# A change to a kernel

A Trainium2 kernel in raw Bass. Each change is traced through the code before it is run; then its result is given, and at the end why.

## The inputs

From the reference program:

~~~python
kernel_name = 'mk_flamingo_gated_d2_seqx_r8_421dc9'
~~~

The reference program's inputs, by name, type and shape:

~~~text
x: float32 [4, 256, 256]
ctx_1024: float32 [4, 256, 128]
mask_BxS2_bf1: bool [4, 256]
g_xattn: float32 [2]
g_ffn: float32 [2]
L0_xattn_in_proj_w: float32 [256, 128]
L0_xattn_conv_w: float32 [256, 1, 4]
L0_xattn_conv_b: float32 [256]
L0_xattn_x_proj_w: float32 [40, 256]
L0_xattn_dt_proj_w: float32 [256, 8]
L0_xattn_dt_proj_b: float32 [256]
L0_xattn_A_log: float32 [256, 16]
L0_xattn_D: float32 [256]
L0_ffn_gate_w: float32 [64, 256]
L0_ffn_wg: float32 [64, 256, 96]
L0_ffn_wu: float32 [64, 256, 96]
L0_ffn_wd: float32 [64, 96, 256]
L1_xattn_Wq: float32 [256, 2048]
L1_xattn_Wk: float32 [128, 1024]
L1_xattn_Wv: float32 [128, 1024]
L1_xattn_Wo: float32 [2048, 256]
L1_ffn_w1: float32 [1024, 256]
L1_ffn_b1: float32 [1024]
L1_ffn_ln_g: float32 [1024]
L1_ffn_ln_b: float32 [1024]
L1_ffn_w2: float32 [256, 1024]
L1_ffn_b2: float32 [256]
~~~

## The kernel

This version passes the check below. Parts that the changes do not touch are left out, as marked.

~~~python
from contextlib import ExitStack
import concourse.bass as bass
from concourse import mybir
ALU = mybir.AluOpType
ACT = mybir.ActivationFunctionType
AX = mybir.AxisListType
F32 = mybir.dt.float32
F32R = mybir.dt.float32r
BF16 = mybir.dt.bfloat16
I32 = mybir.dt.int32
U32 = mybir.dt.uint32
U8 = mybir.dt.uint8
P = 128
class Chain:
    def __init__(self, engine, sem):
        self.engine, self.sem, self.base, self.n = engine, sem, 0, 0
# ... lines 17 to 19 left out
    def wait(self, back=0):
# ... lines 21 to 24 left out
B, L, H, DM = 4, 256, 256, 128
NT = B * L // P
NS, NCONV, DTR = 16, 4, 8
DT = H // P
E, K, CAP, I = 64, 8, 64, 96
SLOTS = E * CAP
NH, NKV, DH = 16, 8, 128
# ... lines 32 to 39 left out
PAD = NCONV - 1
MASKED = -1e30
def build_program(nc, t, out):
    with ExitStack() as ctx:
        mamba_scope = ExitStack()
        def sb(name, shape, dt=F32, scope=ctx):
            return scope.enter_context(nc.sbuf_tensor(name, shape, dt))
        def sem(name):
            return ctx.enter_context(nc.semaphore(name))
        ps = ctx.enter_context(nc.psum_tensor("ps", [P, 8, 512], F32))
# ... lines 50 to 55 left out
        before = sb("before", [P, P], BF16)
# ... lines 57 to 59 left out
        ctxT = sb("ctxT", [P, B, PAD + L])
# ... lines 61 to 70 left out
        mbias = sb("mbias", [P, B, L], BF16)
# ... lines 72 to 75 left out
        def msb(name, shape, dt=F32):
            return sb(name, shape, dt, mamba_scope)
# ... lines 78 to 84 left out
        u = msb("u", [P, DT, B * L])
        dtv = msb("dtv", [P, DT, B * L])
        du = msb("du", [P, DT, B * L])
        sz = msb("sz", [P, NT, L])
        nmr = msb("nmr", [P, NT])
        split = msb("split", [P, B * L], BF16)
# ... lines 91 to 110 left out
        hot = msb("hot", [P, 4, K, E])
# ... lines 112 to 115 left out
        mk8 = msb("mk8", [P, B, L], U8)
        gw_nat = msb("gw_nat", [E, H])
        win = msb("win", [P, DT, DM])
        xpw = msb("xpw", [DTR + 2 * NS, H])
        xpT = msb("xpT", [P, DT, P])
        dtwT = msb("dtwT", [P, H])
        wink = msb("wink", [P, DT, NCONV, DM])
        zeros = msb("zeros", [P, 8 * H])
        winT = msb("winT", [P, DT, NCONV, P])
        rest = msb("rest", [P, B * L])
        dtlow = msb("dtlow", [P, B * L])
# ... lines 127 to 133 stand in the diff
        wscale = sb("wscale", [P, 2])
        ebuf = sb("ebuf", [P, 8 * H])
        xe = ebuf[:, 0:4 * H].rearrange("p (a h) -> p a h", a=4)
        xeT = ebuf[:, 4 * H:6 * H].rearrange("p (a b c) -> p a b c", a=2, b=2)
        eo = xn[:, 4:8, :]
        sg = sb("sg", [P, 2, I])
        hg = sb("hg", [P, 2, I])
        hT = sb("hT", [I, 2, P])
        prep_scope = ExitStack()
        def psb(name, shape, dt=F32):
            return sb(name, shape, dt, prep_scope)
        wq = psb("wq", [P, 2, NH * DH])
        wkv = psb("wkv", [P, 2, NKV * DH])
# ... lines 147 to 150 left out
        wqT = psb("wqT", [P, 2, 2, L])
        wkT, wvT = (v[:].rearrange("p a b -> p (a b)").bitcast(F32).rearrange("p (g d) -> p g d", g=NKV)
# ... lines 153 to 158 left out
        def gate_up_weights(slot):
            return wgu[:, slot] if slot < RING else wgu_last[:]
        def down_weights(slot):
            return wdn[:, slot] if slot < RING else wdn_last[:]
        G = sb("G", [P, 2, K, H])
        xb = ebuf[:, 0:2 * H].rearrange("p (a h) -> p a h", a=2)
        mb = sb("mb", [P, L], BF16)
        spare = sb("spare", [P, 2])
        spare_pool = sb("spare_pool", [P, 2])
        spare_act = sb("spare_act", [P, 2])
        idx_b = sb("idx_b", [P, 2 * K], I32)
# ... lines 170 to 178 stand in the diff
        psum_ = sb("psum_", [P, 2, 2])
# ... lines 180 to 186 stand in the diff
        lng, lnb, b1v = (flat_a[:, k * FI:(k + 1) * FI] for k in (2, 3, 4))
        b2v = flat_b[:, 0:H]
        xq = flat_b[:, H:2 * H].bitcast(BF16)
        xqT = flat_b[:, 2 * H:3 * H].bitcast(BF16)
        hq = flat_b[:, 3 * H:7 * H].bitcast(BF16)
        hqT = flat_b[:, 7 * H:11 * H].bitcast(BF16)
        yb = flat_b[:, 11 * H:13 * H].rearrange("p (a n) -> p a n", a=2)
        hmid = [G[:, k, 0:FI // H, :].rearrange("p a h -> p (a h)") for k in range(2)]
        scratch = [G[:, k, FI // H:2 * FI // H, :].rearrange("p a h -> p (a h)") for k in range(2)] + \
            [v[:].rearrange("p a b l -> p (a b l)") for v in (pr, pn)]
# ... lines 197 to 208 left out
        d_zero, d_kv, d_qo, d_ffn = sem("d_zero"), sem("d_kv"), sem("d_qo"), sem("d_ffn")
# ... lines 210 to 225 left out
        da_ready, pool_dbu, dve_dbu = sem("da_ready"), sem("pool_dbu"), sem("dve_dbu")
        scanned, hc_ready, y_added = sem("scanned"), sem("hc_ready"), sem("y_added")
# ... lines 228 to 235 left out
        d_eo = [sem(f"d_eo{k}") for k in range(4)]
        kvT_in_psum, kvT_ready = sem("kvT_in_psum"), sem("kvT_ready")
        wqT_in_psum, wqT_ready = sem("wqT_in_psum"), sem("wqT_ready")
        mn_done, mn_hi, mn_ready = sem("mn_done"), sem("mn_hi"), sem("mn_ready")
        wabs_ready, wsum_done, wtern_ready = sem("wabs_ready"), sem("wsum_done"), sem("wtern_ready")
        wternT_in_psum, wternT_ready, mask_ready = sem("wternT_in_psum"), sem("wternT_ready"), sem("mask_ready")
        xeT_in_psum, xeT_ready, gu_done = sem("xeT_in_psum"), sem("xeT_ready"), sem("gu_done")
        sg_ready, hg_ready, turned_h = sem("sg_ready"), sem("hg_ready"), sem("turned_h")
        hT_ready, down_done, eo_ready = sem("hT_ready"), sem("down_done"), sem("eo_ready")
        d_gath = [[sem(f"d_gath{cc}{half}") for half in range(2)] for cc in range(2)]
# ... lines 246 to 258 stand in the diff
        f_q, f_qT_in_psum, f_qT, f_h_done = sem("f_q"), sem("f_qT_in_psum"), sem("f_qT"), sem("f_h_done")
        f_h, f_silu, f_hn, f_clip = sem("f_h"), sem("f_silu"), sem("f_hn"), sem("f_clip")
        f_act = sem("f_act")
        f_hq, f_hqT_in_psum, f_hqT, f_y, f_out = (sem("f_hq"), sem("f_hqT_in_psum"), sem("f_hqT"), sem("f_y"),
                                                  sem("f_out"))
        mb_ready = sem("mb_ready")
        f_mean = sem("f_mean")
        f_front, f_back, f_end = sem("f_front"), sem("f_back"), sem("f_end")
        comb_steps, ln_steps, inv_steps = sem("comb_steps"), sem("ln_steps"), sem("inv_steps")
        block = ctx.enter_context(nc.Block())
        def wait_count(engine, s, n):
            if not isinstance(n, int) or n > 0:
                engine.wait_ge(s, n)
        def bank(k):
            return ps[:, k, :]
# ... lines 274 to 276 left out
        def _(sp_):
# ... lines 278 to 298 left out
            def weights(group, slot, wait):
                if wait is not None:
                    sp_.wait_ge(down_done, wait)
                es = slice(group * GROUP, group * GROUP + GROUP) if isinstance(group, int) else \
                    bass.ds(group * GROUP, GROUP)
                done = d_w[slot] if slot < RING else d_ffn
                for k, name in enumerate(("L0_ffn_wg", "L0_ffn_wu")):
# ... lines 306 to 320 left out
            sp_.wait_ge(mn_done, 2 * NKV)
# ... lines 322 to 325 left out
            def rows(p, j, wait):
                if wait is not None:
                    sp_.wait_ge(xeT_in_psum, wait)
                at = slice(P * p, P * p + P) if isinstance(p, int) else bass.ds(P * p, P)
# ... lines 330 to 332 left out
            def feed(r, first, last):
                for j in range(8):
                    if not (last and j >= 4):
                        rows(8 * r + j + 4, j + 4, 8 * r + j + 1)
                    if j % 2 == 0 and not (first and j < 4) and not (last and j >= 2):
# ... lines 338 to 344 left out
            for dst, name in ((b1v, "L1_ffn_b1"), (lng, "L1_ffn_ln_g"), (lnb, "L1_ffn_ln_b"), (b2v, "L1_ffn_b2")):
                dma(dst, t[name].partition_broadcast(P)).then_inc(d_kv, 16)
            out_rows = out.rearrange("b (c p) h -> b p c h", p=P)
            with sp_.Fori(0, B) as b:
                sp_.wait_ge(f_out, b + 1)
                dma(out_rows[bass.ds(b, 1)].rearrange("a p c h -> (a p) c h"), yb).then_inc(d_out, 16)
# ... lines 351 to 355 left out
        def _(pool):
# ... lines 357 to 386 left out
            def scatter(hb, c, k):
                nc.gpsimd.indirect_dma_start(
                    xin, bass.IndirectOffsetOnAxis(ap=idx_s[:, c * K + k:c * K + k + 1], axis=0),
# ... lines 390 to 418 left out
            for c in range(4, NT):
                pool.wait_ge(slots_ready, c + 1)
                for k in range(K):
                    scatter(1, c, k)
            def put(p, j):
                pool.wait_ge(eo_ready, p + 1)
                at = slice(P * p, P * p + P) if isinstance(p, int) else bass.ds(P * p, P)
                pool.dma_start(eout[at], eo[:, j % 4]).then_inc(d_eo[j % 4], 16)
            with pool.Fori(0, NPAIR // 4) as r:
                for j in range(4):
# ... lines 429 to 435 stand in the diff
                    nc.gpsimd.tensor_tensor(spare_pool[:], mhalf[:, 0:2], mhalf[:, 0:2], ALU.mult)
                nc.gpsimd.indirect_dma_start(
                    G[:, cc, k, :], None, eout,
                    bass.IndirectOffsetOnAxis(ap=idx_b[:, cc * K + k:cc * K + k + 1], axis=0),
                    bounds_check=SLOTS, oob_is_err=False).then_inc(d_gath[cc][2 * k // K], 16)
            def root3(b):
                pool.wait_ge(ve3_ready, b + 1)
                nc.gpsimd.tensor_tensor(rstd3[:], ve3[:], mhalf[:, 0:2], ALU.pow)\
                    .then_inc(rstd3_ready, 1)
            def normalise(b, h):
# ... lines 446 to 448 left out
                nc.gpsimd.tensor_tensor(pn[:, h % 2], pr[:, h % 2],
                                        pinv[:, h % 2, :].unsqueeze(2).to_broadcast([P, 2, L]), ALU.mult)\
                    .then_inc(p_ready, 1)
            def root_of(b, which, k):
                src, dst = ((fve, frt), (fms, frm))[k]
                pool.wait_ge(f_var[which], 2 * b + k + 1)
                nc.gpsimd.tensor_tensor(dst[:, which, :], src[:, which, :], mhalf[:, 0:2], ALU.pow)\
# ... lines 456 to 459 left out
            def attend(b, first, last):
                for h in range(NH):
                    if not (first and h == 0):
# ... lines 463 to 485 left out
        def _(act):
            chain = Chain(act, act_steps)
            A = nc.scalar.activation
            act.wait_ge(zeros_ready, 2)
            for k in range(2):
                act.wait_ge(ctxT_in_psum, k + 1)
                A(ctxT[:, 2 * k:2 * k + 2, PAD:], bank(k).rearrange("p (b l) -> p b l", b=2), ACT.Copy)\
                    .then_inc(ctxT_ready, 1)
            for d in range(DT):
                act.wait_ge(winT_in_psum, d + 1)
                A(winT[:, d], bank(2 + d).rearrange("p (k e) -> p k e", k=NCONV), ACT.Copy).then_inc(winT_ready, 1)
            act.wait_ge(d_small, 144)
            for d in range(DT):
                for hb in range(2):
                    act.wait_ge(conv_done, 2 * d + hb + 1)
                    A(u[:, d, 512 * hb:512 * hb + 512], bank(2 * d + hb), ACT.Silu,
# ... lines 502 to 504 left out
            for c in range(NT):
                last = A(sz[:, c, :], x[:, c, :], ACT.Silu, scale=rstd[:, c:c + 1], bias=nmr[:, c:c + 1])
            act.wait_ge(xdbl_done, 2)
            xdbl = ps[:, 4:6, :].rearrange("p a b -> p (a b)")
            for rows in (slice(64, 128), slice(0, 32)):
                A(split[rows, :], xdbl[rows, :], ACT.Copy).then_inc(split_high, 1)
            A(tg[:], gates[:], ACT.Tanh).then_inc(tg_ready, 1)
            A(amat[:], alog[:], ACT.Exp).then_inc(a_exp, 1)
            for d in range(DT):
                act.wait_ge(dtraw_done, 2 * d + 2)
                chain.link(A(sp[2 * d][:], ps[:, 2 * d:2 * d + 2, :].rearrange("p a b -> p (a b)"), ACT.Abs,
                             bias=dtb[:, d:d + 1]))
                A(sp[2 * d + 1][:], sp[2 * d][:], ACT.Exp, scale=-1.0).then_inc(sp_exp, 1)
            for d in range(DT):
                act.wait_ge(sp_u, d + 1)
                A(dtv[:, d], sp[2 * d][:], ACT.Ln).then_inc(sp_ln, 1)
                A((rest, dtlow)[d][:], ps[:, 2 * d:2 * d + 2, :].rearrange("p a b -> p (a b)"), ACT.Relu,
# ... lines 522 to 524 left out
            def decay(hb, m, j):
                i, d = 32 * hb + 4 * m + j, j % 2
                wait_count(act, scanned, i - 1)
                A(bank(d).rearrange("p (b l) -> p b l", b=2)[:, :, 1:],
                  dtv[:, d, 512 * hb:512 * hb + 512].rearrange("p (b l) -> p b l", b=2)[:, :, 1:],
                  ACT.Exp, scale=amat[:, d, bass.ds(2 * m + j // 2, 1)]).then_inc(da_ready, 1)
            def copy_b(hb, m, k):
# ... lines 532 to 536 left out
                A(brow[:, k, :], bank(4 + k), ACT.Copy).then_inc(b_copied, 1)
# ... lines 538 to 542 left out
            for hb in range(2):
# ... lines 544 to 550 left out
                for k in range(2):
                    A(xnT[:, 2 * k:2 * k + 2].rearrange("p a b c -> p (a b c)"), bank(6 + k), ACT.Copy)\
                        .then_inc(xnT_ready, 1)
                act.wait_ge(lsub_ready, hb + 1)
                A(pexp[:], lsub[:], ACT.Exp).then_inc(pexp_ready, 1)
            for k in range(4):
                act.wait_ge(kvT_in_psum, k + 1)
                dst = (wkT, wvT)[k // 2]
                A(dst[:, 4 * (k % 2):4 * (k % 2) + 4, :].rearrange("p a b -> p (a b)"), bank(k), ACT.Copy)\
                    .then_inc(kvT_ready, 1)
            def turned_wq(g):
                act.wait_ge(wqT_in_psum, g + 1)
                if g > 1:
                    act.wait_ge(mn_done, 2 * g - 3)
                A(wqT[:, g % 2].rearrange("p a b -> p (a b)"), bank(4 + g % 2), ACT.Copy).then_inc(wqT_ready, 1)
            turned_wq(0)
# ... lines 567 to 575 stand in the diff
                if not isinstance(p, int) or p > 1:
                    act.wait_ge(gu_done, p - 1)
                A(xeT[:, j % 2].rearrange("p a b -> p (a b)"), bank(j % 2)[:, 0:2 * P], ACT.Copy).then_inc(xeT_ready, 1)
            def gate(p, j):
                act.wait_ge(gu_done, p + 1)
                if not isinstance(p, int) or p > 1:
                    act.wait_ge(hg_ready, p - 1)
                A(sg[:, j % 2, :], ps[:, 2 + j % 2, 0:I], ACT.Silu).then_inc(sg_ready, 1)
            def turned_rows(p, j):
                act.wait_ge(turned_h, p + 1)
                if not isinstance(p, int) or p > 1:
                    act.wait_ge(down_done, p - 1)
                A(hT[:, j % 2, :], ps[0:I, 6 + j % 2, 0:P], ACT.Copy).then_inc(hT_ready, 1)
# ... lines 589 to 597 left out
            with act.Fori(1, NPAIR // 2 - 1) as r:
                for j in range(2):
                    turn(2 * r + j + 2, j)
                    gate(2 * r + j + 1, j + 1)
                    turned_rows(2 * r + j, j)
            gate(NPAIR - 1, 1)
            turned_rows(NPAIR - 2, 0)
            turned_rows(NPAIR - 1, 1)
            for k in range(4):
                act.wait_ge(wternT_in_psum, k + 1)
                dst = w1T[:, k, :] if k < 2 else w2T[:, 4 * k - 8:4 * k - 4, :].rearrange("p a b -> p (a b)")
# ... lines 609 to 615 stand in the diff
            def norm_high(b):
                act.wait_ge(xnT3_in_psum, b + 1)
                A(xnT3[0][:].rearrange("p a b -> p (a b)"), bank(0), ACT.Copy).then_inc(xnT3_hi, 1)
# ... lines 619 to 629 stand in the diff
                wait_count(act, p_ready, i - 1)
                for tt in range(2):
                    last = A(pr[:, h % 2, tt, :], sneg[:, h % 2, tt, :], ACT.Exp, scale=-1.0,
                             bias=smin[:, h % 2, tt:tt + 1], accum_out=psum_[:, h % 2, tt:tt + 1])
                last.then_inc(p_exp, 1)
            def turned_p(b, h):
                i = NH * b + h
# ... lines 637 to 647 stand in the diff
                act.wait_ge(f_qT_in_psum, b + 1)
                A(xqT, bank(0).bitcast(BF16)[:, 0:2 * H], ACT.Copy).then_inc(f_qT, 1)
            def attend(b, first, last):
                for h in range(NH + 3 if last else NH):
                    if h == NH - 2 and not last:
                        norm_high(b + 1)
                    if h == 3 and not first:
                        context_rows_high(b)
                    if not (first and h < 2) and h < NH + 2:
                        turned_p(b, h - 2)
# ... lines 658 to 666 stand in the diff
                        keep_x2(b + 1)
                    if h == NH:
                        turned(0)
                        preload(1, ACT.Silu)
            preload(0, ACT.Exp)
            context_high(0)
# ... lines 673 to 680 stand in the diff
            attend(B - 1, False, True)
            def gelu_silu(b):
                for k in range(2):
                    act.wait_ge(f_h, 2 * b + k + 1)
                    A(hbuf[:, k, :], hbuf[:, k, :], ACT.Silu).then_inc(f_silu, 1)
                for k in range(2):
                    act.wait_ge(f_silu, 2 * b + k + 1)
                    A(hbuf[:, k, :], hbuf[:, k, :], ACT.Gelu, accum_out=fsum[:, k:k + 1]).then_inc(f_act, 1)
                act.wait_ge(f_mean, b + 1)
                for k in range(2):
                    last = A(scratch[k], hbuf[:, k, :], ACT.Square,
                             bias=fmean[:, k:k + 1], accum_out=fdev[:, k:k + 1])
                last.then_inc(f_act, 1)
            def squares(b):
                for k in range(2):
                    act.wait_ge(f_hn, 2 * b + k + 1)
                    A(scratch[2 + k], hbuf[:, k, :], ACT.Square, accum_out=fsq[:, k:k + 1]).then_inc(f_act, 1)
                for k in range(2):
                    act.wait_ge(f_clip, 2 * b + k + 1)
                    A(hq[:, FI * k:FI * k + FI], hbuf[:, k, :], ACT.Copy, bias=-MAGIC).then_inc(f_hq, 1)
                for k in range(2):
                    act.wait_ge(f_hqT_in_psum, 2 * b + k + 1)
                    A(hqT[:, FI * k:FI * k + FI], bank(5 + k).bitcast(BF16), ACT.Copy).then_inc(f_hqT, 1)
# ... lines 704 to 710 left out
        def _(pe):
# ... lines 712 to 722 left out
            for d in range(DT):
                for hb in range(2):
                    pe.wait_ge(ctxT_ready, 2)
                    pe.wait_ge(winT_ready, 2)
                    for k in range(NCONV):
                        last = pe.matmul(bank(2 * d + hb), winT[:, d, k, :], ctxT[:, 2 * hb:2 * hb + 2, k:k + L],
# ... lines 729 to 740 left out
            for hb in range(2):
                for d in range(DT):
                    pe.wait_ge(u_ready, 2 * d + hb + 1)
                    last = pe.matmul(bank(4 + hb), xpT[:, d, :], u[:, d, 512 * hb:512 * hb + 512],
# ... lines 745 to 748 left out
            for d in range(DT):
                for hb in range(2):
                    pe.matmul(bank(2 * d + hb), dtwT[32:32 + DTR, P * d:P * d + P],
# ... lines 752 to 755 left out
            def spread(hb, row, to, s):
                pick = sel[:, bass.ds(row, 1), :].rearrange("p a m -> p (a m)")
                pe.matmul(bank(to), pick, split[:, 512 * hb:512 * hb + 512], start=True, stop=True).then_inc(s, 1)
# ... lines 759 to 765 left out
            def add_states(hb, m, first, last_turn, last_b=False):
                for j in range(4):
                    i = 32 * hb + 4 * m + j
                    pe.wait_ge(hc_ready, i + 1)
                    pe.matmul(bank(2 + j % 2), ident[:], hc[:, j % 2, :], start=(first and j < 2),
# ... lines 771 to 775 left out
            for hb in range(2):
# ... lines 777 to 794 left out
                for b in range(2):
                    for lt in range(2):
                        for d in range(DT):
                            last = pe.transpose(ps[:, 4 + b, H * lt + P * d:H * lt + P * d + P],
                                                yz[:, d, L * b + P * lt:L * b + P * lt + P], ident[:])
# ... lines 800 to 829 left out
            def turn_wq(g):
                if g > 1:
                    pe.wait_ge(wqT_ready, g - 1)
                for hh in range(2):
                    for j in range(2):
                        last = pe.transpose(ps[:, 4 + g % 2, L * hh + P * j:L * hh + P * j + P],
                                            wq[:, j, P * (2 * g + hh):P * (2 * g + hh) + P], ident[:])
                last.then_inc(wqT_in_psum, 1)
            pe.wait_ge(d_qo, 32)
            turn_wq(0)
            pe.wait_ge(kvT_ready, 4)
            for g in range(NKV):
                if g + 1 < NKV:
# ... lines 843 to 856 stand in the diff
                last.then_inc(mn_done, 1)
            def turn_rows(p, j):
                pe.wait_ge(d_xe[j % 4], 16 * (p // 4 + 1) if isinstance(p, int) else 4 * (p - j % 4) + 16)
                if not isinstance(p, int) or p > 1:
                    pe.wait_ge(xeT_ready, p - 1)
                for k in range(2):
                    last = pe.transpose(ps[:, j % 2, P * k:P * k + P], xe[:, j % 4, k::2], ident[:])
                last.then_inc(xeT_in_psum, 1)
            def slot_of(p, j):
                return RING if isinstance(p, int) and p >= NPAIR - 2 else j // 2 % 4
# ... lines 867 to 893 left out
                for e in range(2):
                    last = pe.matmul(ps[CAP * e:CAP * e + CAP, 4 + j % 2, 0:H], hT[:, j % 2, CAP * e:CAP * e + CAP],
                                     down_weights(slot)[0:I, 2 * (j % 2) + e, :], start=True, stop=True)
                last.then_inc(down_done, 1)
            def expert_turn(r, first, last):
                for j in range(8):
                    if not (last and j == 7):
                        turn_rows(8 * r + j + 1, j + 1)
                    gate_up(8 * r + j, j, r)
                    if not (first and j == 0):
# ... lines 904 to 910 stand in the diff
                expert_turn(r, False, False)
            expert_turn(NPAIR // 8 - 1, False, True)
            turn_h(NPAIR - 1, 7)
            down(NPAIR - 2, 6)
            down(NPAIR - 1, 7)
            pe.wait_ge(wabs_ready, 1)
            pe.matmul(ps[:, 3, 0:2], ones[:], wabs[:], start=True, stop=True).then_inc(wsum_done, 1)
            for k in range(4):
                if k % 2 == 0:
                    pe.wait_ge(wtern_ready, k // 2 + 1)
                for j in range(8):
# ... lines 922 to 926 left out
                    last = pe.transpose(bank(4 + k).bitcast(BF16)[:, at:at + P], src, identb[:])
                last.then_inc(wternT_in_psum, 1)
            def mm3(o, lhs, rhs, start, stop):
                pe.matmul(o, lhs[0], rhs[0], start=start, stop=False)
                pe.matmul(o, lhs[0], rhs[1], start=False, stop=False)
                return pe.matmul(o, lhs[1], rhs[0], start=False, stop=stop)
            def turn_xn3(b):
# ... lines 934 to 936 left out
                else:
                    pe.wait_ge(q_ready, NH * b)
                for j in range(2):
                    for cc in range(2):
                        last = pe.transpose(ps[:, 0, L * j + P * cc:L * j + P * cc + P],
                                            xn[:, cc, P * j:P * j + P], ident[:])
                last.then_inc(xnT3_in_psum, 1)
            def queries(b, h):
                i = NH * b + h
                if h % NH == 0:
                    pe.wait_ge(xnT3_ready, b + h // NH + 1)
                wait_count(pe, q_ready, i)
                for j in range(2):
                    last = mm3(ps[:, 0, 0:L], [m[:, h % NH, j, :] for m in mqk],
                               [v[:, j, :] for v in xnT3], j == 0, j == 1)
                last.then_inc(q_done, 1)
            def scores(b, h):
                i = NH * b + h
                pe.wait_ge(q_ready, i + 1)
                if h == 0:
# ... lines 957 to 964 stand in the diff
                pe.wait_ge(p_ready, i + 1)
                wait_count(pe, pT_ready, i - 1)
                for st in range(2):
                    for tt in range(2):
                        last = pe.transpose(ps[:, 3 + h % 2, L * st + P * tt:L * st + P * tt + P],
                                            pn[:, h % 2, tt, P * st:P * st + P], ident[:])
                last.then_inc(pT_in_psum, 1)
            def values(b, h):
                i = NH * b + h
                pe.wait_ge(pT_ready, i + 1)
                if h == 0:
                    pe.wait_ge(rows_ready, b + 1)
                wait_count(pe, o_ready, i)
                for st in range(2):
                    last = pe.matmul(ps[:, 5, 0:L], cS[:, st, :], pT[:, h % 2, st, :], start=(st == 0),
                                     stop=(st == 1))
                last.then_inc(av_done, 1)
            def project(b, h):
                i = NH * b + h
                pe.wait_ge(o_ready, i + 1)
# ... lines 985 to 992 stand in the diff
                for k in range(2):
                    for j in range(2):
                        last = pe.transpose(bank(0).bitcast(BF16)[:, H * k + P * j:H * k + P * j + P],
                                            xq[:, H * k + P * j:H * k + P * j + P], identb[:])
                last.then_inc(f_qT_in_psum, 1)
            def into(b, k):
                if k == 0:
                    pe.wait_ge(f_qT, b + 1)
                for n in range(2):
                    for j in range(2):
                        last = pe.matmul(bank(1 + 2 * k + n), xqT[:, H * k + P * j:H * k + P * j + P],
                                         w1T[:, j, 512 * n:512 * n + 512], start=(j == 0), stop=(j == 1))
                last.then_inc(f_h_done, 1)
            def attend(b, first, last):
                for h in range(NH + 4 if last else NH):
                    if h == NH - 2 and not last:
                        turn_xn3(b + 1)
                    if not (first and h < 2) and h < NH + 2:
# ... lines 1011 to 1013 left out
                    if not (first and h < 3) and h < NH + 3:
# ... lines 1015 to 1017 left out
                    if not (first and h < 4):
# ... lines 1019 to 1033 left out
            def out_of(b):
                for k in range(2):
                    pe.wait_ge(f_hq, 2 * b + k + 1)
                    for j in range(FT):
                        at = FI * k + P * j
                        last = pe.transpose(bank(5 + k).bitcast(BF16)[:, P * j:P * j + P], hq[:, at:at + P], identb[:])
# ... lines 1040 to 1055 left out
        def _(dve):
# ... lines 1057 to 1059 left out
            V.memset(ctxT[:, :, 0:PAD], 0.0).then_inc(zeros_ready, 1)
# ... lines 1061 to 1095 left out
            chain.link(V.tensor_tensor(rest[64:128, :], xdbl[64:128, :], split[64:128, :], ALU.subtract))
            chain.link(V.tensor_copy(split[64:128, :], rest[64:128, :]))
            chain.link(V.tensor_tensor(rest[96:128, :], rest[96:128, :], split[96:128, :], ALU.subtract))
# ... lines 1099 to 1104 left out
            for d in range(DT):
                dve.wait_ge(sp_u, d + 1)
                chain.link(V.scalar_tensor_tensor(sp[2 * d + 1][:], sp[2 * d][:], -1.0, sp[2 * d + 1][:],
                                                  ALU.add, ALU.subtract))
                dve.wait_ge(sp_ln, d + 1)
                chain.link(V.tensor_tensor(dtv[:, d], dtv[:, d], sp[2 * d + 1][:], ALU.subtract))
# ... lines 1111 to 1114 left out
            for k in range(2):
                last = V.memset(bank(k).rearrange("p (b l) -> p b l", b=2)[:, :, 0:1], 0.0)
            last.then_inc(a_ready, 1)
            def drive(m):
                dve.wait_ge(b_copied, 16 + 2 * m + 1)
                dve.wait_ge(scanned, 32 + 4 * m - 3)
                V.tensor_tensor(dbu[:, 0, :], du[:, 0, 512:1024], bank(4), ALU.mult).then_inc(dve_dbu, 1)
            def scan(hb, m, j):
# ... lines 1123 to 1131 left out
                V.tensor_tensor_scan(hst[:, j, :], bank(j % 2), dbu[:, j, :], 0.0, ALU.mult, ALU.add)\
                    .then_inc(scanned, 1)
            def read_out(hb, m, j):
# ... lines 1135 to 1138 left out
                V.tensor_tensor(hc[:, j % 2, :], hst[:, j, :], bank(6 + j // 2), ALU.mult).then_inc(hc_ready, 1)
            def scan_four(hb, m, first, last_turn):
                for j in range(4):
# ... lines 1142 to 1146 left out
                    elif not first:
                        read_out(hb, m - 1, 3)
            for hb in range(2):
# ... lines 1150 to 1158 left out
                for d in range(DT):
                    chain.step(V.scalar_tensor_tensor(yz[:, d, :], u[:, d, 512 * hb:512 * hb + 512],
                                                      dskip[:, d:d + 1], bank(2 + d), ALU.mult, ALU.add))
# ... lines 1162 to 1170 left out
                for b in range(2):
                    part = half[:, 512 * b:512 * b + 512]
                    chain.step(V.scalar_tensor_tensor(part, bank(4 + b), tg[:, 0:1], part, ALU.mult, ALU.add))
# ... lines 1174 to 1185 left out
                for c in range(4 * hb, 4 * hb + 4):
                    V.tensor_scalar(xn[:, c, :], x[:, c, :], mv[:, c, 0:1], rstd[:, c:c + 1],
                                    ALU.subtract, ALU.mult).then_inc(xn_ready, 1)
# ... lines 1189 to 1191 left out
                V.tensor_tensor(lsub[:], logits, nmax[:].unsqueeze(2).to_broadcast([P, 4, E]), ALU.subtract)\
# ... lines 1193 to 1223 left out
                        chain.wait(back=2 if c < 4 else 1 if c < 5 else 0)
                        at = K * (4 * hb + c - 2)
                        V.tensor_copy(idx_s[:, at:at + K], slotk[:, c - 2, :]).then_inc(slots_ready, 1)
                span = slice(4 * K * hb, 4 * K * (hb + 1))
                chain.step(V.tensor_scalar(keep[:], slotk[:], float(SLOTS), None, ALU.is_lt))
                chain.step(V.tensor_scalar(slotg[:], slotk[:], float(SLOTS), None, ALU.min))
                chain.wait()
                chain.step(V.tensor_tensor(keep[:], keep[:], top8[:], ALU.mult))
                V.tensor_copy(idx_g[:, span], slotg[:].rearrange("p c k -> p (c k)"))
                chain.wait()
# ... lines 1234 to 1245 stand in the diff
                    dve.wait_ge(turned_h, p - 1)
                V.tensor_tensor(hg[:, j % 2, :], sg[:, j % 2, :], ps[:, 2 + j % 2, I:2 * I], ALU.mult)\
                    .then_inc(hg_ready, 1)
            def take_out(p, j):
                dve.wait_ge(down_done, p + 1)
                if not isinstance(p, int) or p > 3:
                    dve.wait_ge(d_eo[j % 4], 16 * (p // 4) if isinstance(p, int) else 4 * (p - j % 4))
                V.tensor_copy(eo[:, j % 4, :], ps[:, 4 + j % 2, 0:H]).then_inc(eo_ready, 1)
            gated(0, 0)
            gated(1, 1)
# ... lines 1256 to 1268 left out
            def add_choice(b, cc, k):
                c = 2 * b + cc
                w = wv[:, bass.ds(c * K + k, 1)]
# ... lines 1272 to 1280 left out
            def add_experts(b, cc):
                c = 2 * b + cc
                xc = x[:, bass.ds(c, 1), :].rearrange("p a h -> p (a h)")
# ... lines 1284 to 1297 left out
            def next_indices(b):
                V.tensor_copy(idx_b[:], idx_g[:, bass.ds(2 * b * K, 2 * K)]).then_inc(idx_here, 1)
            def norm3(b):
                dve.wait_ge(rstd3_ready, b + 1)
                if isinstance(b, int) and b == 0:
                    dve.wait_ge(d_scat, 16 * NT * K)
                else:
                    dve.wait_ge(xnT3_in_psum, b)
                for cc in range(2):
                    last = V.tensor_scalar(xn[:, cc, :], xb[:, cc, :], mv[:, cc, 0:1], rstd3[:, cc:cc + 1],
                                           ALU.subtract, ALU.mult)
                last.then_inc(xn3_ready, 1)
            def low(dst, src, hi, s):
                V.tensor_tensor(dst, src, hi.bitcast(F32), ALU.subtract).then_inc(s, 1)
# ... lines 1312 to 1329 stand in the diff
                wait_count(dve, p_exp, i - 1)
                if h == 0:
                    dve.wait_ge(mb_ready, b + 1)
                hold()
                for tt in range(2):
                    last = V.tensor_tensor_reduce(sneg[:, h % 2, tt, :], ps[:, 1 + h % 2, L * tt:L * tt + L], mb[:],
                                                  -(DH ** -0.5), 3e38, ALU.add, ALU.min,
                                                  accum_out=smin[:, h % 2, tt:tt + 1])
                last.then_inc(s_masked, 1)
            def inverse(b, h):
                i = NH * b + h
                dve.wait_ge(p_exp, i + 1)
                wait_count(dve, p_ready, i - 1)
                V.reciprocal(pinv[:, h % 2, :], psum_[:, h % 2, :]).then_inc(inv_steps, 1)
# ... lines 1344 to 1354 stand in the diff
                for tt in range(2):
                    xc = x[:, bass.ds(2 * b + tt, 1), :].rearrange("p a h -> p (a h)")
                    last = V.scalar_tensor_tensor(xc, ps[:, 6 + tt, 0:H], tg[:, 1:2], xc, ALU.mult, ALU.add)
                last.then_inc(x3_ready, 1)
            def steps_of(s, per, b, done=0):
                n = [done]
                def step(ins):
                    n[0] += 1
                    assert n[0] <= per
                    ins.then_inc(s, 1)
# ... lines 1365 to 1377 left out
            def front_stats(b):
                step, sync = steps_of(f_front, 17, b)
                step(V.tensor_copy(xb, x[:, bass.ds(2 * b, 2), :]))
# ... lines 1381 to 1389 left out
            def front_norm(b):
                step, sync = steps_of(f_front, 17, b, 5)
                dve.wait_ge(f_root[0], 2 * b + 1)
                for k in range(2):
                    step(V.tensor_scalar(xn[:, k, :], xb[:, k, :], mv[:, k, 0:1], frt[:, 0, k:k + 1],
                                         ALU.subtract, ALU.mult))
# ... lines 1396 to 1406 left out
            def front_round(b):
# ... lines 1408 to 1413 left out
                step(V.tensor_scalar(flat, flat, MAGIC, 127.0, ALU.subtract, ALU.min))
                sync()
                V.tensor_scalar(xq, flat, -128.0, None, ALU.max).then_inc(f_q, 1)
            def hidden(b, k):
                dve.wait_ge(f_h_done, 2 * b + k + 1)
                wait_count(dve, f_hq, 2 * b - 1 + k if not isinstance(b, int) or b else 0)
                for j in range(2):
                    last = V.scalar_tensor_tensor(hbuf[:, k, 512 * j:512 * j + 512], bank(1 + 2 * k + j),
# ... lines 1422 to 1430 left out
            def attend(b, first, last):
                if not last:
                    next_indices(b + 1)
                for h in range(NH + 3 if last else NH):
                    if h == NH - 2 and not last:
                        norm_low(b + 1)
                    if h == 4 and not first:
                        add_attention(b - 1)
                    if not (first and h < 1) and h < NH + 1:
                        inverse(b, h - 1)
                    if h < NH:
# ... lines 1442 to 1452 stand in the diff
                    if h in (8, 11) and not last:
                        add_experts(b + 1, h // 11)
                    if h == 12 and not last:
                        norm3(b + 1)
                    if last and h == 5:
                        chain.link(V.tensor_scalar(wmean[:], wmean[:], 1.0 / 127.0, None, ALU.mult))
                        dve.wait_ge(xnT3_in_psum, B)
                        front_stats(0)
                    if last and h == 7:
                        front_norm(0)
# ... lines 1463 to 1482 left out
            chain.link(V.tensor_scalar(wmean[:], ps[:, 3, 0:2], 1.0 / (H * FI), 1e-5, ALU.mult, ALU.max))
            chain.link(V.reciprocal(wscale[:], wmean[:]))
            for k, flat in enumerate((w1.rearrange("p a h -> p (a h)"), w2.rearrange("p a b -> p (a b)"))):
                chain.link(V.tensor_scalar(flat, flat, wscale[:, k:k + 1], MAGIC, ALU.mult, ALU.add))
                chain.link(V.tensor_scalar(flat, flat, MAGIC, 1.0, ALU.subtract, ALU.min))
                if k:
                    dve.wait_ge(wternT_in_psum, 2)
                V.tensor_scalar(wtern, flat, -1.0, None, ALU.max).then_inc(wtern_ready, 1)
            for cc in range(2):
                for k in range(K):
# ... lines 1493 to 1502 stand in the diff
            attend(B - 1, False, True)
            dve.wait_ge(x3_ready, B)
            def back(b):
                step, sync = steps_of(f_back, 9, b)
                dve.wait_ge(f_mean, b + 1)
                for k in range(2):
                    step(V.scalar_tensor_tensor(hmid[k], hbuf[:, k, :], fmean[:, k:k + 1], lng,
                                                ALU.add, ALU.mult))
                spread_of(b)
                dve.wait_ge(f_root[1], 2 * b + 1)
# ... lines 1513 to 1530 left out
            def finish(b):
# ... lines 1532 to 1537 left out
                V.scalar_tensor_tensor(yb, yb, tg[:, 3:4], x[:, bass.ds(2 * b, 2), :], ALU.mult, ALU.add)\
                    .then_inc(f_out, 1)
            def turn(b, first):
                front_stats(b + 1)
                if not first:
# ... lines 1543 to 1559 left out
def kernel(**inputs):
# ... lines 1561 to 1565 left out
    for name, value in inputs.items():
# ... lines 1567 to 1571 left out
        tensors[key] = nc.dram_tensor(f"in_{key}", a.shape, mybir.dt.from_np(a.dtype), kind="ExternalInput").ap()
    out = nc.dram_tensor("out_0", (B, L, H), F32, kind="ExternalOutput").ap()
# ... lines 1574 to 1576 left out
~~~

## The check

Each version is built for the chip and then run in the instruction-level simulator with its race detector on. The run must end, and the outputs must be finite and agree with the reference within bounds. A version can fail by a data race, a semaphore race, a deadlock, NaN or inf, wrong values, a read of memory that it has not written, or a refusal by the build. The simulator fills memory that was never written with NaN and refuses most reads of bytes that still belong to an earlier tile.

## Change 1, to the kernel above

~~~diff
--- before.py
+++ after.py
@@ -127,7 +127,8 @@
         sp = [msb(f"sp{k}", [P, B * L]) for k in range(4)]
         mamba_scope.close()
         mqk = [sb(f"mqk{k}", [P, NH, 2, DM], F32R) for k in range(2)]
-        nvo = [sb(f"nvo{k}", [P, NH, H], F32R) for k in range(2)]
+        nvo_both = sb("nvo_both", [P, 2, NH, H])
+        nvo = nvo_both[:, 0]
         w1T = sb("w1T", [P, 2, FI], BF16)
         w2T = sb("w2T", [P, FT, H], BF16)
         wmean = sb("wmean", [P, 2])
@@ -170,9 +171,9 @@
         ve3 = sb("ve3", [P, 2])
         rstd3 = sb("rstd3", [P, 2])
         xnT3 = [sb(f"xnT3_{k}", [P, 2, L], F32R) for k in range(2)]
-        cT = [sb(f"cT{k}", [P, L], F32R) for k in range(2)]
+        cT = sb("cT", [P, L])
         cS = sb("cS", [P, 2, DM])
-        qT = [sb(f"qT{k}", [P, 2, L], F32R) for k in range(2)]
+        qT = sb("qT", [P, 2, L])
         sneg = ebuf[:, 2 * H:6 * H].rearrange("p (a b l) -> p a b l", a=2, b=2)
         smin = sb("smin", [P, 2, 2])
         pr = sb("pr", [P, 2, 2, L])
@@ -180,7 +181,7 @@
         pinv = sb("pinv", [P, 2, 2])
         pn = sb("pn", [P, 2, 2, L])
         pT = sb("pT", [P, 2, 2, L])
-        oT = [sb(f"oT{k}", [P, 2, L], F32R) for k in range(2)]
+        oT = sb("oT", [P, 2, L])
         flat_a = wgu[:].rearrange("p a b c d -> p (a b c d)")
         flat_b = wdn[:].rearrange("p a b c -> p (a b c)")
         hbuf = flat_a[:, 0:2 * FI].rearrange("p (a n) -> p a n", a=2)
@@ -246,13 +247,13 @@
         combined, ve3_ready, rstd3_ready = sem("combined"), sem("ve3_ready"), sem("rstd3_ready")
         xn3_ready, xnT3_in_psum, xnT3_hi, xnT3_ready = (sem("xn3_ready"), sem("xnT3_in_psum"), sem("xnT3_hi"),
                                                         sem("xnT3_ready"))
-        c_hi, c_ready, rows_ready = sem("c_hi"), sem("c_ready"), sem("rows_ready")
+        c_ready, rows_ready = sem("c_ready"), sem("rows_ready")
         idx_here, x2_kept = sem("idx_here"), sem("x2_kept")
-        q_done, q_hi, q_ready = sem("q_done"), sem("q_hi"), sem("q_ready")
+        q_done, q_ready = sem("q_done"), sem("q_ready")
         s_done, s_masked, p_exp, p_inv, p_ready = (sem("s_done"), sem("s_masked"), sem("p_exp"), sem("p_inv"),
                                                    sem("p_ready"))
         pT_in_psum, pT_ready = sem("pT_in_psum"), sem("pT_ready")
-        av_done, o_hi, o_ready, o_added = sem("av_done"), sem("o_hi"), sem("o_ready"), sem("o_added")
+        av_done, o_ready, o_added = sem("av_done"), sem("o_ready"), sem("o_added")
         x3_ready = sem("x3_ready")
         f_var = [sem("f_var0"), sem("f_var1")]
         f_root = [sem("f_root0"), sem("f_root1")]
@@ -429,7 +430,8 @@
                     put(4 * r + j, j)
             for k in range(4):
                 pool.wait_ge(d_eo[k], 16 * (NPAIR // 4))
-            pool.wait_ge(mn_ready, 2 * NKV)
+            pool.wait_ge(mn_ready, NKV)
+            pool.wait_ge(mn_hi, 2 * NKV)
             def gather(b, cc, k):
                 if cc == 0 and k == 0:
                     pool.wait_ge(idx_here, b + 1)
@@ -567,9 +569,9 @@
             for g in range(NKV):
                 if g + 1 < NKV:
                     turned_wq(g + 1)
-                for k, dst in enumerate((mqk, nvo)):
+                for k, dst in enumerate((mqk[0], nvo)):
                     act.wait_ge(mn_done, 2 * g + k + 1)
-                    A(dst[0][:, 2 * g:2 * g + 2].rearrange("p a b c -> p (a b c)" if k == 0 else "p a b -> p (a b)"),
+                    A(dst[:, 2 * g:2 * g + 2].rearrange("p a b c -> p (a b c)" if k == 0 else "p a b -> p (a b)"),
                       bank(6 - 4 * (g % 2) + k), ACT.Copy).then_inc(mn_hi, 1)
             def turn(p, j):
                 act.wait_ge(xeT_in_psum, p + 1)
@@ -609,7 +611,7 @@
                 A(dst, bank(4 + k).bitcast(BF16), ACT.Copy).then_inc(wternT_ready, 1)
             def context_high(b):
                 wait_count(act, s_done, NH * b)
-                A(cT[0][:], ctxT[:, bass.ds(b, 1), PAD:].rearrange("p a l -> p (a l)"), ACT.Copy).then_inc(c_hi, 1)
+                A(cT[:], ctxT[:, bass.ds(b, 1), PAD:].rearrange("p a l -> p (a l)"), ACT.Copy).then_inc(c_ready, 1)
             def context_rows_high(b):
                 wait_count(act, av_done, NH * b)
                 A(cS[:], ctx_tm[:, bass.ds(2 * b, 2), :], ACT.Copy).then_inc(rows_ready, 1)
@@ -619,11 +621,11 @@
             def keep_x2(b):
                 act.wait_ge(combined, 2 * b + 2)
                 A(x[:, bass.ds(2 * b, 2), :], xb, ACT.Copy).then_inc(x2_kept, 1)
-            def q_high(b, h):
+            def turned_q(b, h):
                 i = NH * b + h
                 act.wait_ge(q_done, i + 1)
                 wait_count(act, s_done, i - 1)
-                A(qT[0][:, h % 2], bank(0)[:, 0:L], ACT.Copy).then_inc(q_hi, 1)
+                A(qT[:, h % 2], bank(0)[:, 0:L], ACT.Copy).then_inc(q_ready, 1)
             def exps(b, h):
                 i = NH * b + h
                 act.wait_ge(s_masked, i + 1)
@@ -637,11 +639,11 @@
                 act.wait_ge(pT_in_psum, i + 1)
                 wait_count(act, av_done, i - 1)
                 A(pT[:, h % 2].rearrange("p a b -> p (a b)"), bank(3 + h % 2), ACT.Copy).then_inc(pT_ready, 1)
-            def o_high(b, h):
+            def turned_o(b, h):
                 i = NH * b + h
                 act.wait_ge(av_done, i + 1)
                 wait_count(act, o_added, i - 1)
-                A(oT[0][:, h % 2], bank(5)[:, 0:L], ACT.Copy).then_inc(o_hi, 1)
+                A(oT[:, h % 2], bank(5)[:, 0:L], ACT.Copy).then_inc(o_ready, 1)
             def preload(at, function):
                 A(spare_act[:, at:at + 1], mhalf[:, 0:1], function)
             def turned(b):
@@ -658,9 +660,9 @@
                     if h == NH - 1 and not last:
                         context_high(b + 1)
                     if not (first and h < 3):
-                        o_high(b, h - 3)
+                        turned_o(b, h - 3)
                     if not (last and h + 2 >= NH):
-                        q_high(b, h + 2)
+                        turned_q(b, h + 2)
                     if h < NH:
                         exps(b, h)
                     if h == 12 and not last:
@@ -673,8 +675,8 @@
             context_rows_high(0)
             norm_high(0)
             keep_x2(0)
-            q_high(0, 0)
-            q_high(0, 1)
+            turned_q(0, 0)
+            turned_q(0, 1)
             attend(0, True, False)
             with act.Fori(1, B - 1) as b:
                 attend(b, False, False)
@@ -843,14 +845,14 @@
                     turn_wq(g + 1)
                 pe.wait_ge(wqT_ready, g + 1)
                 if g > 1:
-                    pe.wait_ge(mn_ready, 2 * g - 3)
+                    pe.wait_ge(mn_ready, g - 1)
                 for hh in range(2):
                     for j in range(2):
                         last = pe.matmul(ps[:, 6 - 4 * (g % 2), L * hh + P * j:L * hh + P * j + P],
                                          wqT[:, g % 2, hh, P * j:P * j + P], wkT[:, g, :], start=True, stop=True)
                 last.then_inc(mn_done, 1)
                 if g > 1:
-                    pe.wait_ge(mn_ready, 2 * g - 2)
+                    pe.wait_ge(mn_hi, 2 * g - 2)
                 for hh in range(2):
                     last = pe.matmul(ps[:, 7 - 4 * (g % 2), L * hh:L * hh + L], wvT[:, g, :], wo[:, 2 * g + hh, :],
                                      start=True, stop=True)
@@ -904,7 +906,8 @@
                         turn_h(8 * r + j - 1, (j - 1) % 8)
                     if not (first and j < 2):
                         down(8 * r + j - 2, (j - 2) % 8)
-            pe.wait_ge(mn_ready, 2 * NKV)
+            pe.wait_ge(mn_ready, NKV)
+            pe.wait_ge(mn_hi, 2 * NKV)
             turn_rows(0, 0)
             expert_turn(0, True, False)
             with pe.Fori(1, NPAIR // 8 - 1) as r:
@@ -957,8 +960,8 @@
                     pe.wait_ge(c_ready, b + 1)
                 wait_count(pe, s_masked, i - 1)
                 for tt in range(2):
-                    last = mm3(ps[:, 1 + h % 2, L * tt:L * tt + L],
-                               [q[:, h % 2, P * tt:P * tt + P] for q in qT], [v[:] for v in cT], True, True)
+                    last = pe.matmul(ps[:, 1 + h % 2, L * tt:L * tt + L], qT[:, h % 2, P * tt:P * tt + P], cT[:],
+                                     start=True, stop=True)
                 last.then_inc(s_done, 1)
             def turn_p(b, h):
                 i = NH * b + h
@@ -985,8 +988,8 @@
                 if h == 0:
                     wait_count(pe, x3_ready, b)
                 for tt in range(2):
-                    last = mm3(ps[:, 6 + tt, 0:H], [v[:, h % 2, P * tt:P * tt + P] for v in oT],
-                               [n[:, h % NH, :] for n in nvo], h % NH == 0, h % NH == NH - 1)
+                    last = pe.matmul(ps[:, 6 + tt, 0:H], oT[:, h % 2, P * tt:P * tt + P], nvo[:, h % NH, :],
+                                     start=(h % NH == 0), stop=(h % NH == NH - 1))
                 last.then_inc(o_added, 1)
             def turn_in(b):
                 pe.wait_ge(f_q, b + 1)
@@ -1234,12 +1237,10 @@
                 V.tensor_tensor(wv[:, span].rearrange("p (c k) -> p c k", c=4), keep[:],
                                 wsum[:].unsqueeze(2).to_broadcast([P, 4, K]), ALU.mult).then_inc(idx_ready, 1)
             for g in range(NKV):
-                for k, dst in enumerate((mqk, nvo)):
-                    dve.wait_ge(mn_hi, 2 * g + k + 1)
-                    shape = "p a b c -> p (a b c)" if k == 0 else "p a b -> p (a b)"
-                    V.tensor_tensor(dst[1][:, 2 * g:2 * g + 2].rearrange(shape), bank(6 - 4 * (g % 2) + k),
-                                    dst[0][:, 2 * g:2 * g + 2].rearrange(shape).bitcast(F32), ALU.subtract)\
-                        .then_inc(mn_ready, 1)
+                dve.wait_ge(mn_hi, 2 * g + 1)
+                V.tensor_tensor(mqk[1][:, 2 * g:2 * g + 2].rearrange("p a b c -> p (a b c)"), bank(6 - 4 * (g % 2)),
+                                mqk[0][:, 2 * g:2 * g + 2].rearrange("p a b c -> p (a b c)").bitcast(F32),
+                                ALU.subtract).then_inc(mn_ready, 1)
             def gated(p, j):
                 dve.wait_ge(sg_ready, p + 1)
                 if not isinstance(p, int) or p > 1:
@@ -1312,18 +1313,10 @@
             def batch_mask(b):
                 wait_count(dve, s_masked, NH * b)
                 V.tensor_copy(mb[:], mbias[:, bass.ds(b, 1), :].rearrange("p a l -> p (a l)")).then_inc(mb_ready, 1)
-            def context_low(b):
-                dve.wait_ge(c_hi, b + 1)
-                low(cT[1][:], ctxT[:, bass.ds(b, 1), PAD:].rearrange("p a l -> p (a l)"), cT[0][:], c_ready)
             def norm_low(b):
                 dve.wait_ge(xnT3_hi, b + 1)
                 low(xnT3[1][:].rearrange("p a b -> p (a b)"), bank(0), xnT3[0][:].rearrange("p a b -> p (a b)"),
                     xnT3_ready)
-            def q_low(b, h):
-                i = NH * b + h
-                dve.wait_ge(q_hi, i + 1)
-                wait_count(dve, s_done, i - 1)
-                low(qT[1][:, h % 2], bank(0)[:, 0:L], qT[0][:, h % 2], q_ready)
             def masked(b, h):
                 i = NH * b + h
                 dve.wait_ge(s_done, i + 1)
@@ -1344,11 +1337,6 @@
                 dve.wait_ge(inv_steps, i + 1)
                 V.tensor_scalar(pinv[:, h % 2, :], pinv[:, h % 2, :], alive[:, bass.ds(b + h // NH, 1)], None,
                                 ALU.mult).then_inc(p_inv, 1)
-            def o_low(b, h):
-                i = NH * b + h
-                dve.wait_ge(o_hi, i + 1)
-                wait_count(dve, o_added, i - 1)
-                low(oT[1][:, h % 2], bank(5)[:, 0:L], oT[0][:, h % 2], o_ready)
             def add_attention(b):
                 dve.wait_ge(o_added, NH * b + NH)
                 dve.wait_ge(x2_kept, b + 1)
@@ -1442,11 +1430,6 @@
                         masked(b, h)
                     if h == NH - 1 and not last:
                         batch_mask(b + 1)
-                        context_low(b + 1)
-                    if not (first and h < 3):
-                        o_low(b, h - 3)
-                    if not (last and h + 2 >= NH):
-                        q_low(b, h + 2)
                     if 4 <= h < 12 and not last:
                         for k in range(2):
                             add_choice(b + 1, h // 4 - 1, 2 * (h % 4) + k)
@@ -1493,10 +1476,7 @@
                     add_choice(0, cc, k)
                 add_experts(0, cc)
             norm3(0)
-            context_low(0)
             norm_low(0)
-            q_low(0, 0)
-            q_low(0, 1)
             attend(0, True, False)
             with dve.Fori(1, B - 1) as b:
                 attend(b, False, False)
~~~

### Trace

1. Hunks in order.
- `nvo` pair of F32R tensors becomes `nvo_both` [P,2,NH,H] F32, with `nvo = nvo_both[:, 0]`.
- `cT`, `qT`, `oT` become single F32 tensors.
- `c_hi`, `q_hi`, `o_hi` are removed.
- Pool end-of-prep wait becomes `mn_ready` NKV plus `mn_hi` 2*NKV.
- ACT prep copies write `mqk[0]` and `nvo`, banks 6/7 and 2/3.
- `context_high`, `turned_q`, `turned_o` now increment `c_ready`, `q_ready`, `o_ready`; their call sites are renamed.
- PE prep waits become `mn_ready` g-1 and `mn_hi` 2g-2; the PE wait before the experts matches Pool's.
- `scores` and `project` become single matmuls.
- DVE prep subtracts only for `mqk[1]`.
- `context_low`, `q_low`, `o_low` and their calls are removed.

2. Space and addresses. Two nvo tensors of 16 KiB become one of 32 KiB, so the next tensor starts at the same offset. `cT` loses 1 KiB, `qT` 2 KiB, `oT` 2 KiB, so tensors opened later (`cS`, `pr`, `pn`, `pT`) move down by up to 5 KiB. Could one now cover a prep tensor still being read? Those tensors are first written in the attention phase, after the expert phase. PE enters the experts after `mn_ready` >= 8 and `mn_hi` >= 16, and attention semaphores descend from that work. The prep reads behind those counts precede it. The lines between the printed allocations are left out.

3. Prep counts. ACT gives `mn_hi` 2 per g; DVE gives `mn_ready` 1 per g, after `dve.wait_ge(mn_hi, 2 * g + 1)`.
- For g=0 and g=1, PE has no wait, and banks 6,7 then 2,3 are fresh.
- For g=2, PE waits `mn_ready` >= 1 before rewriting bank 6: DVE's subtract for g=0 is done, and it itself waited for ACT's copy. Before bank 7 it waits `mn_hi` >= 2, which is ACT's `nvo` copy for g=0, now the only reader of bank 7.
- For g=7, `mn_ready` >= 6 is g=5's subtract, and `mn_hi` >= 12 is g=5's second copy.
- End totals are 8 and 16; the final waits ask for exactly those. Each semaphore has one incrementing engine, so no count can be met by a foreign increment.

4. Can DVE leave prep too early? It ends on `mn_hi` >= 15, not 16. Its next work is `gated(0, 0)`, which waits `sg_ready`; ACT raises that in `gate`, after every prep copy in its strict FIFO and after `gu_done` from a PE that waited on `mn_hi` 16. Banks 2 and 3 are therefore settled before DVE reads them.

5. Shapes. `nvo` is [P,16,256], so `nvo[:, 2*g:2*g+2]` flattens by "p a b -> p (a b)" to 512, one bank wide. `mqk[0]` is [P,16,2,128] and flattens to 512 too. In `project`, `nvo[:, h % NH, :]` is [128,256], and `oT` supplies [128,128]. In `scores`, `qT` gives [128,128] and `cT[:]` [128,256]. Both operands of each matmul are F32; the kernel already multiplies F32 by F32 in `values`, and TensorE writes fp32 to PSUM. Nothing mixes F32 with F32R: `queries` keeps F32R throughout.

6. Accumulation. The two `tt` matmuls of `scores` share a bank, each with `start=True`. The Trainium skill's PSUM page says first_mm clears the bits of the bank but not data, so columns 0:256 survive; with one matmul per half, nothing is accumulated onto cleared bits. `project` uses banks 6 and 7 apart, starting at `h % NH == 0` and stopping at 15; a head passed as -1 gives 15, the same slot as before.

7. `qT` and bank 0. `turned_q` waits `q_done` i+1 and `s_done` i-1. For i=2, `s_done` >= 1 means `scores` 0 finished with slot 0. At i=17, `s_done` >= 16 frees slot 1 from head 15. `queries` for head i waits `q_ready` i, now posted when ACT's copy of bank 0 completes, and no DVE q read remains. Does `norm_low` on DVE still protect bank 0? `queries` with `h % NH == 0` waits `xnT3_ready`, which `norm_low` posts.

8. Can xnT3 be overwritten during queries? `turn_xn3` waits `q_ready, NH * b`, so all earlier queries have finished before the transpose; `norm_high` and then `norm_low` follow it.

9. `oT` and bank 5. `turned_o` waits `av_done` i+1 and `o_added` i-1; at i=2, project 0 is done with slot 0. `values` waits `o_ready` i before rewriting bank 5. `project` waits `o_ready` i+1. All three are covered.

10. `cT`. `context_high(b)` waits `s_done` NH*b, so batch b-1's sixteen scores are done; `scores` at h=0 waits `c_ready` b+1. The copy reads `ctxT[..., PAD:]`, which ACT itself wrote.

11. Removed waits on DVE: `q_hi`, `o_hi`, `c_hi`, plus `s_done` and `o_added` lower bounds. Who used them indirectly? The suspect is `xb`: `keep_x2(b+1)` on ACT reads it at h=12, and batch b+2's combine overwrites it in the next attend from h=8. Formerly `q_hi` from h=13 ordered this. `masked` still waits `p_exp` i-1 and `inverse` waits `p_exp` i+1; by h=4 of the next attend those exps are ones ACT ran after `keep_x2`. ACT is strict FIFO, and `add_attention` also waits `x2_kept` on the preceding batch. At the tail, `front_stats(0)` at h=5 follows the same `p_exp` waits. The order survives.

12. Other DVE writers. `masked` reuses `sneg` and `smin` under `p_exp` i-1; `inverse` reuses `pinv` under `p_ready` i-1; `norm3` waits `xnT3_in_psum`; `add_attention` waits `o_added` for banks 6 and 7. None leaned on a removed wait.

13. Deadlock. ACT's order of calls is unchanged, DVE has only fewer waits, and each ready semaphore is posted earlier in the chain than before. At h=4 of a middle attend, `add_attention(b-1)` needs sixteen projects; head 15's `turned_o` is at ACT h=2, which needs `masked` 0 and 1, already issued on DVE. The cycle does not form.

14. Values. `nvo_both[:, 1]` is never written, and no printed line reads it. The products go from three F32R terms to one full F32 product, so nothing in the arithmetic is dropped.

15. Weighing. No fault was found in the printed lines. The riskiest new access is ACT's copy of bank 0 releasing PE directly; `wait_count(pe, q_ready, i)` closes it, and `xnT3_ready` covers DVE's remaining read. Residual doubt lies in left-out lines and the shifted allocations. The forecast is a pass.

Verdict before the run: it passes the check (chance of passing: 88 in 100).

### Result

The version passed the check. It also gave the right result on a Trainium2 chip.

## Why change 1 passed

A near version failed with a data race:

~~~text
RaceCondition: Single-core race (core 0)
WRITE(hot) without proper synchronization with prior op WRITE(wq) that updates d_qo to 16, but this WRITE only waited on d_qo >= 0. The prior op is SDMA packets on HWDGE queue of SP (qSPDynamicHW) engines 0,1,2,3,4,5,6,7,8,9,10,11,12,13,14,15 (#33 on engine 0).
Prior Instruction I-90 :  SP DMACopy out=[dt.float32@wq_set:[[4096, 128], [2048, 2], [1, 2048]]] in=[dt.float32@in_L1_xattn_Wq_set:[[2048, 128], [262144, 2], [1, 2048]]] queue=qSPDynamicHW mode=Copy oob_is_err=True cce_op=AluOpType.bypass single_packet=False ant_dge_precooked=True  update:S[d_qo]+=16
[cut]
~~~

From that version to this one:

~~~diff
--- before.py
+++ after.py
@@ -128,5 +128,6 @@
         mamba_scope.close()
         mqk = [sb(f"mqk{k}", [P, NH, 2, DM], F32R) for k in range(2)]
-        nvo = sb("nvo", [P, NH, H])
+        nvo_both = sb("nvo_both", [P, 2, NH, H])
+        nvo = nvo_both[:, 0]
         w1T = sb("w1T", [P, 2, FI], BF16)
         w2T = sb("w2T", [P, FT, H], BF16)
~~~

The fragile place is the address layout. `mamba_scope.close()` frees tensors such as `hot`, and `mqk`, `nvo` and later the prep tensors are then placed over that space. `wq` is loaded by DMA while mamba work may still run, so its safety rests on which mamba bytes it covers.

The earlier kernel held two `nvo` tensors of [P, NH, H] in F32R, 16 KiB each per partition. The near version kept one, so everything allocated after it, `wq` included, started 16 KiB lower. Its message names the pair: `WRITE(hot)` against the earlier `WRITE(wq)` that updates `d_qo` to 16, with the hot write having "only waited on d_qo >= 0". No semaphore wait ordered the two writes to the shared bytes.

`nvo_both = sb("nvo_both", [P, 2, NH, H])` restores 32 KiB, and `nvo = nvo_both[:, 0]` uses half. `wq` returns to its old address, where the existing DMA waits suffice. The 5 KiB saved by `cT`, `qT` and `oT` comes from tensors opened after `wq`, so it cannot move it. The deciding rule, that unordered writes to shared bytes race, comes from the message; the Trainium skill's DMA page likewise makes the completion semaphore the ordering a DMA offers. The exact offset of `hot` and the waits before the `wq` DMA are not printed.

The trace in hindsight. The forecast was right. Step 2 decided it with "the next tensor starts at the same offset", recounted as 16 + 16 = 32 KiB. It did not carry this to `wq` over mamba bytes such as `hot`; it asked only whether tensors moved by 5 KiB could land on prep data. The one danger that the near run shows was closed without being named.

Two details are false, though nothing turned on them. Step 2 has `cS`, `pr`, `pn` and `pT` move by up to 5 KiB; `oT` is opened after them, so `cS` moves by 1 KiB and the other three by 3 KiB. Step 3 says that for g=0 and g=1 PE has no wait and the banks are fresh; PE waits `wqT_ready`, and banks 2 and 3 had held the transposes that ACT copied out under `kvT_in_psum`, which `pe.wait_ge(kvT_ready, 4)` releases before the loop. Steps 2 and 11 rested partly on left-out lines: the allocations between the printed ones, and the bodies of `add_choice` and `add_experts`, which would show the `xb` writes. The result shows no race from these shifts or from dropping the `q_hi` waits in this simulator run, and the chip run gave the right result.

To carry over. When a change shrinks a tensor in a kernel that reuses a closed scope's SBUF, check which still-live bytes each later tensor then covers, above all one that an early DMA fills. An unused half of a buffer can be what keeps those addresses apart.
